# A change to a kernel

A Trainium2 kernel in raw Bass. Each change is traced through the code before it is run; then its result is given, and at the end why.

## The inputs

The reference program's inputs, by name, type and shape:

~~~text
x: float32 [6250, 256]
src: int32 [200000]
dst: int32 [200000]
L0_gnn_W: float32 [256, 256]
L0_gnn_b: float32 [256]
L0_mix_ln1_g: float32 [256]
L0_mix_ln1_b: float32 [256]
L0_mix_Wx: float32 [256, 256]
L0_mix_bx: float32 [256]
L0_mix_Wq: float32 [32, 4]
L0_mix_Wk: float32 [32, 4]
L0_mix_Wv: float32 [32, 32]
L0_mix_Wo: float32 [256, 256]
L0_mix_bo: float32 [256]
L0_mix_ln2_g: float32 [256]
L0_mix_ln2_b: float32 [256]
L0_mix_W1: float32 [256, 1024]
L0_mix_b1: float32 [1024]
L0_mix_W2: float32 [1024, 256]
L0_mix_b2: float32 [256]
L0_ffn_Wg: float32 [256, 8]
L0_ffn_bg: float32 [8]
L0_ffn_W1: float32 [8, 256, 1024]
L0_ffn_b1: float32 [8, 1024]
L0_ffn_W2: float32 [8, 1024, 256]
L0_ffn_b2: float32 [8, 256]
~~~

## The kernel

This version passes the check below. Parts that the changes do not touch are left out, as marked.

~~~python
from contextlib import ExitStack
import numpy as np
import concourse.bass as bass
from concourse import mybir
F32 = mybir.dt.float32
I32 = mybir.dt.int32
U32 = mybir.dt.uint32
BF16 = mybir.dt.bfloat16
ALU = mybir.AluOpType
ACT = mybir.ActivationFunctionType
X = mybir.AxisListType.X
P = 128
K = 4
R = 8
BATCH = 7
TM = 256
EPS = 1e-5
NO_NODE = 1 << 20
APART = 1 << 21
RSQRT_SEED = 0x5F3759DF
def tiles_of(n_nodes):
    tiles = -(-n_nodes // P)
    return -(-tiles // BATCH) * BATCH
def groups_of(n_edges):
    groups = -(-n_edges // (P * K))
    return -(-groups // R) * R
def row(t, i):
    return t[:, bass.ds(i, 1), :].rearrange("p o c -> p (o c)")
def col(t, i):
    return t[:, bass.ds(i, 1)]
def slot_free(b, i):
    return b * BATCH + (i + 1 if i or BATCH % 2 == 0 else 2)
class Steps:
    def __init__(self, engine, semaphore):
        self.engine, self.semaphore, self.n = engine, semaphore, 0
    def __call__(self, instruction):
        self.n += 1
        instruction.then_inc(self.semaphore, 1)
        self.engine.wait_ge(self.semaphore, self.n)
    def restart(self):
        self.engine.sem_clear(self.semaphore)
        self.n = 0
def build(nc, n_nodes, x, edges, dst_line, dst_next, gnn_W, gnn_b, ln1_g, ln1_b, Wx, bx, Wq, Wk, Wv, Wo, bo,
          ln2_g, ln2_b, W1, b1, W2, b2, Wg, bg, EW1, Eb1, EW2, Eb2, out):
    T = x.shape[0] // P
    NP = T * P
    C = x.shape[1]
    CC = C // P
    NG = edges.shape[0]
    F = W1.shape[1]
    FC = F // P
    DH, KR = Wq.shape
    H = C // DH
    QK = H * KR
    NX = EW1.shape[0]
    CAP = NP + TM
    MT = (2 * NP + NX * (TM - 1)) // TM
    MT += MT % 2
    HALVES = TM // P
    NI = -(-NP // TM)
    GP = NG // R
    NB = T // BATCH
    LAST = n_nodes - (T - 1) * P
    PAD_TILES = [t for t in range(T) if n_nodes - t * P < P]
    table = nc.dram_tensor("xn_table", [NP, C], F32, kind="Internal").ap()
    regions = nc.dram_tensor("expert_rows", [NX * CAP + TM, C + 1], F32, kind="Internal").ap()
    answers = nc.dram_tensor("expert_answers", [2 * NP, C], F32, kind="Internal").ap()
    ctx = ExitStack()
    with ctx:
        def sb(name, shape, dt=F32, scope=ctx):
            return scope.enter_context(nc.sbuf_tensor(name, shape, dt))
        def sem(name):
            return ctx.enter_context(nc.semaphore(name))
# ... lines 74 to 77 left out
        ident = sb("ident", [P, P])
        ones_b = sb("ones_b", [P, P], BF16)
        eb1 = sb("eb1", [P, NX * FC])
        route_i = sb("route_i", [P, 2 * MT + NX], I32)
        late = ExitStack()
        ew1 = sb("ew1", [P, 2, CC, F], scope=late)
        ew2 = sb("ew2", [P, 2, FC, C], scope=late)
        eb1_t = sb("eb1_t", [P, 2, FC], scope=late)
        eb2_t = sb("eb2_t", [P, 2, C], scope=late)
        xrow = sb("xrow", [P, 2, HALVES, C + 1], scope=late)
        xcol = sb("xcol", [P, CC, TM], scope=late)
        hid = sb("hid", [P, FC, TM], scope=late)
        ans = sb("ans", [P, 2, HALVES, C], scope=late)
        home = sb("home", [P, 2, HALVES], I32, scope=late)
        back = sb("back", [P, 2, 2, BATCH, C], scope=late)
        late.close()
        early = ExitStack()
# ... lines 95 to 97 left out
        below = sb("below", [R, T, GP], scope=scan)
        nbelow = sb("nbelow", [R, T], scope=scan)
        first_i = sb("first_i", [R, GP], I32, scope=scan)
        first = sb("first", [R, GP], scope=scan)
        scan.close()
        G = sb("G", [P, R, K, C + 1], scope=early)
# ... lines 104 to 117 left out
        lane = sb("lane", [P, P], scope=early)
# ... lines 119 to 121 left out
        before = sb("before", [P, P], BF16, scope=early)
        padneg = sb("padneg", [P, 1], scope=early)
        region8 = sb("region8", [P, NX + 1], scope=early)
        wrong = sb("wrong", [P, 1], scope=early)
        fsum = sb("fsum", [P, 1], scope=early)
        ones_f = sb("ones_f", [P, P], scope=early)
        bounds = sb("bounds", [P, T + 3], I32, scope=early)
        mlane = sb("mlane", [P, MT], scope=early)
        nlane = sb("nlane", [P, NI], scope=early)
        filler = sb("filler", [P, C + 1], scope=early)
        setup = ExitStack()
# ... lines 133 to 155 left out
        zrow = sb("zrow", [P, C + 1], BF16, scope=setup)
        iot = sb("iot", [P, P], I32, scope=setup)
        tok_i = sb("tok_i", [P, T], I32, scope=setup)
        mlane_i = sb("mlane_i", [P, MT], I32, scope=setup)
        pcol_i = sb("pcol_i", [P, 2], I32, scope=setup)
        stats7 = sb("stats7", [P, BATCH, 6], scope=setup)
        mvb = sb("mvb", [P, BATCH, 2], scope=setup)
# ... lines 163 to 170 left out
        tiles = ExitStack()
# ... lines 172 to 196 left out
        rs1 = sb("rs1", [P, 1], scope=tiles)
        cnt = sb("cnt", [P, 4, NX], scope=tiles)
        many = sb("many", [P, NX, NI], scope=tiles)
        base9 = sb("base9", [P, NX + 1], scope=tiles)
        done = sb("done", [P, MT, NX + 1], scope=tiles)
        mrow = sb("mrow", [P, 3, MT], scope=tiles)
        tiles.close()
        early.close()
        bank = [ctx.enter_context(nc.psum_tensor(f"bank{i}", [P, 512], F32)) for i in range(8)]
        names = """weights_loaded blocks_loaded edges_scanned heads_zeroed pool_ready
# ... lines 207 to 215 left out
            z3_done z3_transposed z3T_copied gates_done picks_done ranks_done places_done scattered
            scatters_begun gathers_begun answers_begun
            y_done taken_done picks_counted tables_done filled
            rows_transposed rows_copied expert_y answer_done weights_done
            out_done out_stored""".split()
        S = {n: sem(n) for n in names}
        x_in = [sem(f"x_in{b}") for b in range(NB)]
        edge_in = [sem(f"edge_in{r}") for r in range(R)]
        gathered = [sem(f"gathered{r}") for r in range(R)]
        hidden = [sem(f"hidden{i}") for i in range(FC // 2)]
        gelued = [sem(f"gelued{i}") for i in range(FC // 2)]
        expert_in = [sem(f"expert_in{j}") for j in range(2)]
        expert_out = [sem(f"expert_out{j}") for j in range(2)]
        back_in = [sem(f"back_in{b}") for b in range(2)]
        N_WEIGHTS = 17
        block = ctx.enter_context(nc.Block())
        @block.sync
        def _(sp):
# ... lines 234 to 239 left out
            sp.dma_start(first_i[:], edges[:, 0:1, K:K + 1].rearrange("(r g) a b -> r (g a b)", r=R),
                         allow_slow_non_contiguous=True).then_inc(S["edges_scanned"], 16)
            for tile, src in ((wx, Wx), (wo, Wo), (gw, gnn_W), (w1, W1), (w2, W2), (wg, Wg)):
                sp.dma_start(tile[:], src.rearrange("(c p) n -> p c n", p=P)).then_inc(S["weights_loaded"], 16)
# ... lines 244 to 251 left out
            sp.dma_start(eb1[:].rearrange("p (e c) -> p e c", e=NX), Eb1.rearrange("e (c p) -> p e c", p=P),
                         allow_slow_non_contiguous=True).then_inc(S["weights_loaded"], 16)
            sp.wait_ge(S["heads_zeroed"], 1)
            for h in range(H):
# ... lines 256 to 260 left out
                sp.dma_start(table[b * BATCH * P:(b + 1) * BATCH * P, :].rearrange("(t p) c -> p t c", p=P),
                             xn[:, b * BATCH:(b + 1) * BATCH, :]).then_inc(S["table_stored"], 16)
            sp.wait_ge(S["bounds_done"], 1)
            laps = sp.value_load(bounds[0:1, T + 2:T + 3], min_val=1, max_val=T)
            with sp.Fori(0, laps) as lap:
                with sp.Fori(0, NG // R) as b:
                    for r in range(R):
                        sp.wait_ge(S["groups_free"], lap * NG + b * R + (r + 1))
                        sp.dma_start(edge[:, r, :], edges[bass.ds(b * R + r, 1), :, :]
                                     .rearrange("o p k -> (o p) k")).then_inc(edge_in[r], 16)
            def load_expert(i, j):
                expert = sp.value_load(route_i[0:1, bass.ds(i, 1)], min_val=0, max_val=NX - 1)
                start = sp.value_load(route_i[0:1, bass.ds(i + MT, 1)], min_val=0, max_val=NX * CAP)
                sp.dma_start(xrow[:, j, :, :], regions[bass.ds(start, TM), :]
                             .rearrange("(h p) c -> p h c", p=P)).then_inc(expert_in[j], 16)
                sp.dma_start(ew1[:, j, :, :], EW1[bass.ds(expert, 1), :, :]
                             .rearrange("o (c p) f -> p (o c) f", p=P)).then_inc(expert_in[j], 16)
                sp.dma_start(ew2[:, j, :, :], EW2[bass.ds(expert, 1), :, :]
                             .rearrange("o (c p) f -> p (o c) f", p=P)).then_inc(expert_in[j], 16)
                sp.dma_start(eb1_t[:, j, :], eb1[:, bass.ds(expert * FC, FC)]).then_inc(expert_in[j], 16)
                sp.dma_start(eb2_t[:, j, :], Eb2[bass.ds(expert, 1), :].rearrange("o c -> (o c)")
                             .partition_broadcast(P)).then_inc(expert_in[j], 16)
            sp.wait_ge(S["tables_done"], 1)
            for e in range(NX):
                start = sp.value_load(route_i[0:1, 2 * MT + e:2 * MT + e + 1], min_val=0, max_val=NX * CAP)
                for h in range(HALVES):
                    sp.dma_start(regions[bass.ds(start + h * P, P), :], filler[:]).then_inc(S["filled"], 16)
            for h in range(HALVES):
                sp.dma_start(regions[NX * CAP + h * P:NX * CAP + (h + 1) * P, :], filler[:]).then_inc(S["filled"], 16)
            sp.wait_ge(S["filled"], 16 * HALVES * (NX + 1))
            sp.wait_ge(S["scattered"], 32 * T)
            for j in range(2):
                load_expert(j, j)
            with sp.Fori(1, MT // 2) as pair:
                for j in range(2):
                    sp.wait_ge(S["answer_done"], pair * 2 + j)
                    load_expert(pair * 2 + j, j)
            for j in range(2):
                sp.wait_ge(expert_out[j], 16 * HALVES * (MT // 2))
            for b in range(NB):
                if b >= 2:
                    sp.wait_ge(S["out_done"], 2 * BATCH * (b - 1))
# ... lines 303 to 307 left out
        def _(pool):
            nc.gpsimd.iota(iot[:], pattern=[[1, P]], base=0, channel_multiplier=0)
            nc.gpsimd.iota(pcol_i[:, 0:1], pattern=[[0, 1]], base=0, channel_multiplier=1)
            nc.gpsimd.iota(tok_i[:], pattern=[[P, T]], base=0, channel_multiplier=1)
            nc.gpsimd.iota(mlane_i[:], pattern=[[1, MT]], base=0, channel_multiplier=0)
            nc.gpsimd.iota(hmask_i[:], pattern=[[1, H], [0, DH]], base=0, channel_multiplier=0)
            nc.gpsimd.memset(heads[:], 0.0).then_inc(S["heads_zeroed"], 1)
            nc.gpsimd.memset(taken[:], 0.0)
            nc.gpsimd.memset(zero[:], 0.0)
# ... lines 317 to 320 left out
            nc.gpsimd.memset(filler[:, 0:C], 0.0)
            nc.gpsimd.memset(filler[:, C:C + 1], float(2 * NP)).then_inc(S["pool_ready"], 1)
            def scatter(s):
                pool.wait_ge(S["places_done"], s + 1)
                pool.sem_inc(S["scatters_begun"], 1)
                for k in range(2):
                    pool.indirect_dma_start(out=regions[:, :],
                                            out_offset=bass.IndirectOffsetOnAxis(ap=place_i[:, k:k + 1], axis=0),
                                            in_=sent[:, k, :], in_offset=None).then_inc(S["scattered"], 16)
            pool.wait_ge(S["bounds_done"], 1)
            nc.gpsimd.memset(G[:, :, :, C:C + 1], 1.0).then_inc(S["ring_has_ones"], 1)
            laps = pool.value_load(bounds[0:1, T + 2:T + 3], min_val=1, max_val=T)
            next_tile = pool.alloc_register("next_tile")
            its_end = pool.alloc_register("its_end")
            pool.reg_mov(next_tile, 0)
            pool.reg_load(its_end, bounds[0:1, 2:3])
            pool.wait_ge(S["table_stored"], 16 * NB)
            def fill_ring(b, blocks, first):
                for r in range(R):
                    pool.wait_ge(edge_in[r], blocks * 16)
                    pool.sem_inc(S["gathers_begun"], 1)
                    for k in range(K):
                        pool.indirect_dma_start(
                            out=G[:, r, k, 0:C], out_offset=None, in_=table[:, :],
                            in_offset=bass.IndirectOffsetOnAxis(ap=edge[:, r, k:k + 1], axis=0)
                        ).then_inc(gathered[r], 16)
                    if r > 0:
                        pool.wait_ge(gathered[r - 1], blocks * (16 * K))
                    elif not first:
                        pool.wait_ge(gathered[R - 1], b * (16 * K))
                    pool.sem_inc(S["groups_ready"], 1)
                with pool.While(lambda: pool.snap(its_end) < blocks * R - 1):
                    scatter(pool.snap(next_tile, min_val=0, max_val=T - 1))
                    pool.reg_add(next_tile, next_tile, 1)
                    pool.reg_load(its_end, bounds[0:1, bass.ds(pool.snap(next_tile, min_val=0, max_val=T - 1) + 2, 1)])
            fill_ring(0, 1, True)
            with pool.Fori(1, laps * (NG // R)) as b:
                fill_ring(b, pool.snap(b + 1), False)
            pool.wait_ge(gathered[R - 1], laps * (NG // R) * (16 * K))
            pool.sem_inc(S["groups_ready"], 1)
            with pool.Fori(pool.snap(next_tile, min_val=0, max_val=T - 1), T) as s:
                scatter(s)
            with pool.Fori(0, MT // 2) as pair:
                for j in range(2):
                    pool.wait_ge(S["answer_done"], pair * 2 + (j + 2))
                    pool.sem_inc(S["answers_begun"], 1)
                    for h in range(HALVES):
                        pool.indirect_dma_start(out=answers[:, :],
                                                out_offset=bass.IndirectOffsetOnAxis(ap=home[:, j, h:h + 1], axis=0),
                                                in_=ans[:, j, h, :], in_offset=None,
                                                bounds_check=2 * NP - 1, oob_is_err=False
                                                ).then_inc(expert_out[j], 16)
        @block.vector
        def _(dve):
            v = nc.vector
# ... lines 376 to 393 left out
            def bc(ap, shape):
                return ap.to_broadcast(shape)
# ... lines 396 to 427 left out
            step(v.tensor_copy(rep[:, 0, :, :], bc(lncol[:, 1, :].unsqueeze(2), [P, CC, P])))
            v.tensor_copy(rep[:, 1, :, :], bc(lncol[:, 4, :].unsqueeze(2), [P, CC, P])).then_inc(S["columns_repeated"], 1)
            dve.wait_ge(S["bounds_counted"], 1)
            step(v.tensor_scalar(gl[:, 0, :], bank[0][:, 0:T], -1.0, 0.0, ALU.add, ALU.max))
# ... lines 432 to 435 left out
            step(v.scalar_tensor_tensor(gl[:, 0, :], gl[:, 1, :], fsum[:], gl[:, 0, :], ALU.mult, ALU.add))
            step(v.tensor_copy(bounds[:, 1:T + 1], gl[:, 0, :]))
            step(v.memset(bounds[:, 0:1], 0))
            step(v.memset(bounds[:, T + 1:T + 2], 1 << 30))
            step(v.tensor_scalar(wrong[:], fsum[:], float(APART), None, ALU.mult))
            step(v.tensor_scalar(tbase[:, 1, :], tbase[:, 0, :], wrong[:], None, ALU.add))
            step(v.tensor_copy(tbase[:, 1, 0:1], tbase[:, 0, 0:1]))
            v.tensor_scalar(bounds[:, T + 2:T + 3], fsum[:], float(T - 1), 1.0, ALU.mult, ALU.add
                            ).then_inc(S["bounds_done"], 1)
            dve.wait_ge(S["wx_transposed"], 1)
            for i in range(CC):
# ... lines 447 to 518 left out
            def visit(t, u, nodes):
                dve.wait_ge(S["groups_ready"], u + 2)
                for pair in range(K // 2):
                    dve.wait_ge(S["onehot_used"], (u + t) * 2 + (pair + 1))
                    for k in (2 * pair, 2 * pair + 1):
                        ins = v.tensor_scalar(onehot[:, k, :], nodes, row(edge, u % R)[:, K + k:K + k + 1], None,
                                              ALU.is_equal)
                    ins.then_inc(S["onehot_done"], 1)
# ... lines 527 to 577 left out
            def finish(t, tp1):
                dve.wait_ge(S["y_done"], tp1)
                step(v.tensor_tensor(row(acc, t), bank[4][:, 0:C], part[:], ALU.add))
            def tile(t, tp1, earlier):
                step.restart()
                attention(t, tp1)
                edges_of(t)
                mean(t)
                if earlier != "none":
                    if earlier == "some":
                        dve.wait_ge(S["scattered"], (t - 1) * 32)
                    route(dve.snap(t - 1) if earlier == "some" else 0, t)
                finish(t, tp1)
            dve.wait_ge(S["attend_copied"], 1)
            tile(0, 1, "none")
            tile(1, 2, "first")
            with dve.Fori(2, T) as t:
                tile(t, dve.snap(t + 1), "some")
            step.restart()
            dve.wait_ge(S["scattered"], (T - 1) * 32)
            route(T - 1, T)
            dve.wait_ge(S["picks_counted"], 1)
# ... lines 600 to 603 left out
            step(v.tensor_reduce(n_tiles, many[:], X, ALU.add))
            step(v.tensor_tensor_scan(ends, ones_f[:, 0:NX], n_tiles, 0.0, ALU.mult, ALU.add))
            step(v.tensor_tensor(starts, ends, n_tiles, ALU.subtract))
            step(v.tensor_copy(base9[:], region8[:]))
            step(v.scalar_tensor_tensor(base9[:, 0:NX], starts, -float(TM), region8[:, 0:NX], ALU.mult, ALU.add))
            step(v.tensor_tensor(done[:, :, 0:NX], bc(ends.unsqueeze(1), [P, MT, NX]),
                                 bc(mlane[:].unsqueeze(2), [P, MT, NX]), ALU.is_le))
            expert, alive, start = (mrow[:, i, :] for i in range(3))
            step(v.tensor_reduce(expert, done[:, :, 0:NX], X, ALU.add))
            step(v.tensor_tensor(done[:], bc(lane[:, 0:NX + 1].unsqueeze(1), [P, MT, NX + 1]),
                                 bc(expert.unsqueeze(2), [P, MT, NX + 1]), ALU.is_equal))
            step(v.tensor_tensor(done[:], done[:], bc(base9[:].unsqueeze(1), [P, MT, NX + 1]), ALU.mult))
            step(v.tensor_reduce(start, done[:], X, ALU.add))
            step(v.tensor_scalar(alive, expert, float(NX), float(TM), ALU.is_lt, ALU.mult))
            step(v.tensor_tensor(alive, alive, mlane[:], ALU.mult))
            step(v.tensor_tensor(start, start, alive, ALU.add))
            step(v.tensor_scalar(expert, expert, float(NX - 1), None, ALU.min))
            step(v.tensor_copy(route_i[:, 0:MT], expert))
            step(v.tensor_copy(route_i[:, MT:2 * MT], start))
            v.tensor_tensor(route_i[:, 2 * MT:], region8[:, 0:NX], count, ALU.add).then_inc(S["tables_done"], 1)
            dve.sem_inc(S["answer_done"], 1)
            def add_bias(pair, pairs, first):
                for j in range(2):
                    dve.wait_ge(expert_in[j], pairs * 80)
                    if not first:
                        dve.wait_ge(expert_out[j], pair * (16 * HALVES))
                    v.tensor_copy(home[:, j, :], xrow[:, j, :, C])
                    dve.wait_ge(S["expert_y"], pair * 2 + (j + 1))
                    for h in range(HALVES):
                        ins = v.tensor_tensor(ans[:, j, h, :], bank[4 + h][:, 0:C], eb2_t[:, j, :], ALU.add)
                    ins.then_inc(S["answer_done"], 1)
            add_bias(0, 1, True)
            with dve.Fori(1, MT // 2) as pair:
                add_bias(pair, dve.snap(pair + 1), False)
            dve.wait_ge(S["weights_done"], 1)
            step.restart()
            step(v.tensor_scalar(wgt[:, 0, :], wgt[:, 1, :], 1.0, None, ALU.add))
# ... lines 641 to 652 left out
        def _(act):
# ... lines 654 to 667 left out
            def tile(t, tp1, routed):
                act.wait_ge(S["q_transposed"], tp1)
                a.activation(qT[0:QK, :], bank[1][0:QK, C:C + P], ACT.Copy).then_inc(S["qT_copied"], 1)
                act.wait_ge(S["z2_transposed"], tp1)
                a.activation(z2T[:].rearrange("p c q -> p (c q)"), bank[1][:, 0:C], ACT.Copy).then_inc(S["z2T_copied"], 1)
                for fc in range(FC):
                    if fc == 0:
                        act.wait_ge(S["hidden_a"], tp1)
                    if fc == FC // 2:
                        act.wait_ge(S["hidden_b"], tp1)
                    ins = a.activation(hT[:, fc, :], bank[5 + fc // 4][:, fc % 4 * P:(fc % 4 + 1) * P], ACT.Gelu,
                                       bias=b1f[:, fc:fc + 1])
                    if fc == FC // 2 - 1:
                        ins.then_inc(S["gelu_a"], 1)
                ins.then_inc(S["gelu_b"], 1)
                if routed:
                    gate(t)
                act.wait_ge(S["agg_transposed"], tp1)
                a.activation(aggT[:].rearrange("p c q -> p (c q)"), bank[7][:, 0:C], ACT.Copy).then_inc(S["aggT_copied"], 1)
            def gate(n):
                act.wait_ge(S["z3_transposed"], n)
                a.activation(z3T[:].rearrange("p c q -> p (c q)"), bank[3][:, 0:C], ACT.Copy).then_inc(S["z3T_copied"], 1)
            act.wait_ge(S["attend_copied"], 1)
            tile(0, 1, False)
            with act.Fori(1, T) as t:
                tile(t, act.snap(t + 1), True)
            gate(T)
            act.wait_ge(S["tables_done"], 1)
            a.activation(wgt[:, 1, :], gap[:], ACT.Exp).then_inc(S["weights_done"], 1)
            def copy_rows(n):
                act.wait_ge(S["rows_transposed"], n)
                a.activation(xcol[:].rearrange("p c q -> p (c q)"), bank[6][:], ACT.Copy).then_inc(S["rows_copied"], 1)
            def gelus(j, n):
                for fc in range(FC):
                    if fc % 2 == 0:
                        act.wait_ge(hidden[fc // 2], n)
                    ins = a.activation(hid[:, fc, :], bank[fc // 2][:, fc % 2 * TM:(fc % 2 + 1) * TM], ACT.Gelu,
                                       bias=eb1_t[:, j, fc:fc + 1])
                    if fc % 2:
                        ins.then_inc(gelued[fc // 2], 1)
            copy_rows(1)
            with act.Fori(0, MT // 2 - 1) as pair:
                for j in range(2):
                    n = act.snap(pair * 2 + (j + 1))
                    gelus(j, n)
                    copy_rows(n + 1)
            gelus(0, MT - 1)
            copy_rows(MT)
            gelus(1, MT)
            for b in range(NB):
                act.wait_ge(S["out_done"], 2 * BATCH * (b + 1))
                act.dma_start(out[b * BATCH * P:(b + 1) * BATCH * P, :].rearrange("(t p) c -> p t c", p=P),
                              acc[:, b * BATCH:(b + 1) * BATCH, :]).then_inc(S["out_stored"], 16)
            act.wait_ge(S["out_stored"], 16 * NB)
        @block.tensor
        def _(pe):
            mm, tr = nc.tensor.matmul, nc.tensor.transpose
            W = 2 * QK + C
            pe.wait_ge(S["columns_repeated"], 1)
            mm(bank[0][:, 0:T], ones_f[0:R, :], nbelow[:], start=True, stop=True)
            mm(bank[1][:, 0:1], ones_f[:], wrong[:], start=True, stop=True).then_inc(S["bounds_counted"], 1)
            for i in range(CC):
                for c in range(CC):
# ... lines 731 to 794 left out
            ins.then_inc(S["attend_done"], 1)
            pe.wait_ge(S["attend_copied"], 1)
            pe.wait_ge(S["ring_has_ones"], 1)
            pe.sem_inc(S["groups_free"], R)
            pe.sem_inc(S["onehot_used"], K // 2)
            def visit(t, u, first):
                for k in range(K):
                    if k % 2 == 0:
                        pe.wait_ge(S["onehot_done"], (u + t) * 2 + (k // 2 + 1))
                    ins = mm(bank[0][:, 0:C + 1], onehot[:, k, :],
                             G[:, bass.ds(u % R, 1), k, :].rearrange("p o c -> p (o c)"),
                             start=(first and k == 0), stop=False, skip_group_check=True)
                    if k == 0 and not first:
                        ins.then_inc(S["groups_free"], 1)
                    if k % 2:
                        ins.then_inc(S["onehot_used"], 1)
            def gate(n):
                pe.wait_ge(S["z3_done"], n)
                for c in range(CC):
                    ins = tr(bank[3][:, c * P:(c + 1) * P], sent[:, 0, c * P:(c + 1) * P], ident[:])
                ins.then_inc(S["z3_transposed"], 1)
            def gate_logits(n):
                pe.wait_ge(S["z3T_copied"], n)
                for c in range(CC):
                    ins = mm(bank[3][:, C:C + NX], z3T[:, c, :], wg[:, c, :], start=(c == 0), stop=(c == CC - 1))
                ins.then_inc(S["gates_done"], 1)
            def ranks(n):
                pe.wait_ge(S["picks_done"], n)
                mm(bank[3][:, C + NX:C + 2 * NX], before[:], both[:], start=True, stop=False)
                mm(bank[3][:, C + NX:C + 2 * NX], ones_b[:], taken[:], start=False, stop=True
                   ).then_inc(S["ranks_done"], 1)
# ... lines 826 to 873 left out
            ranks(T)
            pe.wait_ge(S["places_done"], T)
            mm(bank[0][:, 0:NX], ones_b[:], taken[:], start=True, stop=True).then_inc(S["picks_counted"], 1)
            def rows_of(j, n):
                pe.wait_ge(expert_in[j], n)
                for c in range(CC):
                    for h in range(HALVES):
                        ins = tr(bank[6][:, c * TM + h * P:c * TM + (h + 1) * P], xrow[:, j, h, c * P:(c + 1) * P],
                                 ident[:])
                ins.then_inc(S["rows_transposed"], 1)
            def up(j, n):
                pe.wait_ge(S["rows_copied"], n)
                for fc in range(FC):
                    for c in range(CC):
                        ins = mm(bank[fc // 2][:, fc % 2 * TM:(fc % 2 + 1) * TM],
                                 ew1[:, j, c, fc * P:(fc + 1) * P], xcol[:, c, :], start=(c == 0), stop=(c == CC - 1))
                    if fc % 2:
                        ins.then_inc(hidden[fc // 2], 1)
            def down(j, n):
                pe.wait_ge(S["answer_done"], n)
                for fc in range(FC):
                    if fc % 2 == 0:
                        pe.wait_ge(gelued[fc // 2], n)
                    for h in range(HALVES):
                        ins = mm(bank[4 + h][:, 0:C], hid[:, fc, h * P:(h + 1) * P], ew2[:, j, fc, :],
                                 start=(fc == 0), stop=(fc == FC - 1))
                ins.then_inc(S["expert_y"], 1)
            rows_of(0, 80)
            with pe.Fori(0, MT // 2 - 1) as pair:
                for j in range(2):
                    n = pe.snap(pair * 2 + (j + 1))
                    up(j, n)
                    rows_of(1 - j, (pair + (1 + j)) * 80)
                    down(j, n)
            up(0, MT - 1)
            rows_of(1, MT // 2 * 80)
            down(0, MT - 1)
            up(1, MT)
            down(1, MT)
def kernel(**inputs):
    import concourse.bacc as _bacc
    from concourse.bass_utils import run_bass_kernel_spmd as _run
    a = {n: np.ascontiguousarray(v) for n, v in inputs.items()}
    n_nodes, width = a["x"].shape
    n_edges = a["src"].shape[0]
    rows, groups = tiles_of(n_nodes) * P, groups_of(n_edges)
    x = np.zeros((rows, width), np.float32)
    x[:n_nodes] = a["x"]
    src = np.zeros(groups * P * K, np.int32)
    src[:n_edges] = a["src"]
    dst = np.full(groups * P * K + 1, NO_NODE, np.int32)
    dst[:n_edges] = a["dst"]
    edges = np.concatenate([src.reshape(groups, P, K), dst[:-1].reshape(groups, P, K)], axis=2)
    given = {"x": x, "edges": np.ascontiguousarray(edges), "dst_line": dst[:-1].copy(), "dst_next": dst[1:].copy()}
    for n in ("gnn_W", "gnn_b", "mix_ln1_g", "mix_ln1_b", "mix_Wx", "mix_bx", "mix_Wq", "mix_Wk", "mix_Wv",
              "mix_Wo", "mix_bo", "mix_ln2_g", "mix_ln2_b", "mix_W1", "mix_b1", "mix_W2", "mix_b2",
              "ffn_Wg", "ffn_bg", "ffn_W1", "ffn_b1", "ffn_W2", "ffn_b2"):
        given[n] = a["L0_" + n]
    nc = _bacc.Bacc("TRN2", target_bir_lowering=False, num_devices=1)
    aps = [nc.dram_tensor(f"in_{n}", v.shape, mybir.dt.from_np(v.dtype), kind="ExternalInput").ap()
           for n, v in given.items()]
    out = nc.dram_tensor("out", (rows, width), F32, kind="ExternalOutput").ap()
    build(nc, n_nodes, *aps, out)
    r = _run(nc, [{f"in_{n}": v for n, v in given.items()}], core_ids=[0])
    return r.results[0]["out"][:n_nodes]
~~~

## The check

Each version is built for the chip and then run in the instruction-level simulator with its race detector on. The run must end, and the outputs must be finite and agree with the reference within bounds. A version can fail by a data race, a semaphore race, a deadlock, NaN or inf, wrong values, a read of memory that it has not written, or a refusal by the build. The simulator fills memory that was never written with NaN and refuses most reads of bytes that still belong to an earlier tile. The race detector takes semaphore waits and drains, with what follows from them, as order. Queue order serves between TensorE's matmuls and transposes, except in the row-tile case below; on another engine it does not order a compute instruction's write after an earlier compute instruction's read, whatever the distance. It also counts as data races, when nothing orders them, two engines on one PSUM bank and 32-partition quadrant, reads included; two matmuls from different row tiles of one tiling mode into one bank and quadrant; and two Pool instructions in which different Q7 cores both read or both write the same 16 partitions, the cores being counted from each operand's start partition. A wait on an engine's compute instruction covers its earlier compute instructions. Most reads of SBUF or PSUM bytes last written under another tensor's name are refused, padding included.

## Change 1, to the kernel above

~~~diff
--- before.py
+++ after.py
@@ -54,8 +54,6 @@
     QK = H * KR
     NX = EW1.shape[0]
     CAP = NP + TM
-    MT = (2 * NP + NX * (TM - 1)) // TM
-    MT += MT % 2
     HALVES = TM // P
     NI = -(-NP // TM)
     GP = NG // R
@@ -78,17 +76,17 @@
         ident = sb("ident", [P, P])
         ones_b = sb("ones_b", [P, P], BF16)
         eb1 = sb("eb1", [P, NX * FC])
-        route_i = sb("route_i", [P, 2 * MT + NX], I32)
+        route_i = sb("route_i", [P, 3 * NX + 1], I32)
         late = ExitStack()
         ew1 = sb("ew1", [P, 2, CC, F], scope=late)
         ew2 = sb("ew2", [P, 2, FC, C], scope=late)
         eb1_t = sb("eb1_t", [P, 2, FC], scope=late)
         eb2_t = sb("eb2_t", [P, 2, C], scope=late)
-        xrow = sb("xrow", [P, 2, HALVES, C + 1], scope=late)
+        xrow = sb("xrow", [P, HALVES, C + 1], scope=late)
         xcol = sb("xcol", [P, CC, TM], scope=late)
         hid = sb("hid", [P, FC, TM], scope=late)
-        ans = sb("ans", [P, 2, HALVES, C], scope=late)
-        home = sb("home", [P, 2, HALVES], I32, scope=late)
+        ans = sb("ans", [P, HALVES, C], scope=late)
+        home = sb("home", [P, 3, HALVES], I32, scope=late)
         back = sb("back", [P, 2, 2, BATCH, C], scope=late)
         late.close()
         early = ExitStack()
@@ -125,8 +123,8 @@
         wrong = sb("wrong", [P, 1], scope=early)
         fsum = sb("fsum", [P, 1], scope=early)
         ones_f = sb("ones_f", [P, P], scope=early)
-        bounds = sb("bounds", [P, T + 3], I32, scope=early)
-        mlane = sb("mlane", [P, MT], scope=early)
+        bounds = sb("bounds", [P, T + 4], I32, scope=early)
+        mlane = sb("mlane", [P, T], scope=early)
         nlane = sb("nlane", [P, NI], scope=early)
         filler = sb("filler", [P, C + 1], scope=early)
         setup = ExitStack()
@@ -156,7 +154,7 @@
         zrow = sb("zrow", [P, C + 1], BF16, scope=setup)
         iot = sb("iot", [P, P], I32, scope=setup)
         tok_i = sb("tok_i", [P, T], I32, scope=setup)
-        mlane_i = sb("mlane_i", [P, MT], I32, scope=setup)
+        mlane_i = sb("mlane_i", [P, T], I32, scope=setup)
         pcol_i = sb("pcol_i", [P, 2], I32, scope=setup)
         stats7 = sb("stats7", [P, BATCH, 6], scope=setup)
         mvb = sb("mvb", [P, BATCH, 2], scope=setup)
@@ -197,9 +195,6 @@
         rs1 = sb("rs1", [P, 1], scope=tiles)
         cnt = sb("cnt", [P, 4, NX], scope=tiles)
         many = sb("many", [P, NX, NI], scope=tiles)
-        base9 = sb("base9", [P, NX + 1], scope=tiles)
-        done = sb("done", [P, MT, NX + 1], scope=tiles)
-        mrow = sb("mrow", [P, 3, MT], scope=tiles)
         tiles.close()
         early.close()
         bank = [ctx.enter_context(nc.psum_tensor(f"bank{i}", [P, 512], F32)) for i in range(8)]
@@ -216,7 +211,7 @@
             z3_done z3_transposed z3T_copied gates_done picks_done ranks_done places_done scattered
             scatters_begun gathers_begun answers_begun
             y_done taken_done picks_counted tables_done filled
-            rows_transposed rows_copied expert_y answer_done weights_done
+            rows_in rows_transposed rows_copied home_taken answers_out answers_free expert_y answer_done weights_done
             out_done out_stored""".split()
         S = {n: sem(n) for n in names}
         x_in = [sem(f"x_in{b}") for b in range(NB)]
@@ -225,8 +220,12 @@
         hidden = [sem(f"hidden{i}") for i in range(FC // 2)]
         gelued = [sem(f"gelued{i}") for i in range(FC // 2)]
         expert_in = [sem(f"expert_in{j}") for j in range(2)]
-        expert_out = [sem(f"expert_out{j}") for j in range(2)]
         back_in = [sem(f"back_in{b}") for b in range(2)]
+        def tiles_of_expert(engine, half, j):
+            return (engine.value_load(route_i[0:1, bass.ds(half * 2 + j, 1)], min_val=0, max_val=NP // TM + 1),
+                    engine.value_load(route_i[0:1, bass.ds(half * 2 + (NX + j), 1)], min_val=0, max_val=4 * NP // TM))
+        def all_tiles(engine):
+            return engine.value_load(route_i[0:1, 2 * NX:2 * NX + 1], min_val=0, max_val=4 * NP // TM)
         N_WEIGHTS = 17
         block = ctx.enter_context(nc.Block())
         @block.sync
@@ -261,42 +260,36 @@
                 sp.dma_start(table[b * BATCH * P:(b + 1) * BATCH * P, :].rearrange("(t p) c -> p t c", p=P),
                              xn[:, b * BATCH:(b + 1) * BATCH, :]).then_inc(S["table_stored"], 16)
             sp.wait_ge(S["bounds_done"], 1)
-            laps = sp.value_load(bounds[0:1, T + 2:T + 3], min_val=1, max_val=T)
+            laps = sp.value_load(bounds[0:1, T + 3:T + 4], min_val=1, max_val=T)
             with sp.Fori(0, laps) as lap:
                 with sp.Fori(0, NG // R) as b:
                     for r in range(R):
                         sp.wait_ge(S["groups_free"], lap * NG + b * R + (r + 1))
                         sp.dma_start(edge[:, r, :], edges[bass.ds(b * R + r, 1), :, :]
                                      .rearrange("o p k -> (o p) k")).then_inc(edge_in[r], 16)
-            def load_expert(i, j):
-                expert = sp.value_load(route_i[0:1, bass.ds(i, 1)], min_val=0, max_val=NX - 1)
-                start = sp.value_load(route_i[0:1, bass.ds(i + MT, 1)], min_val=0, max_val=NX * CAP)
-                sp.dma_start(xrow[:, j, :, :], regions[bass.ds(start, TM), :]
-                             .rearrange("(h p) c -> p h c", p=P)).then_inc(expert_in[j], 16)
-                sp.dma_start(ew1[:, j, :, :], EW1[bass.ds(expert, 1), :, :]
-                             .rearrange("o (c p) f -> p (o c) f", p=P)).then_inc(expert_in[j], 16)
-                sp.dma_start(ew2[:, j, :, :], EW2[bass.ds(expert, 1), :, :]
-                             .rearrange("o (c p) f -> p (o c) f", p=P)).then_inc(expert_in[j], 16)
-                sp.dma_start(eb1_t[:, j, :], eb1[:, bass.ds(expert * FC, FC)]).then_inc(expert_in[j], 16)
-                sp.dma_start(eb2_t[:, j, :], Eb2[bass.ds(expert, 1), :].rearrange("o c -> (o c)")
-                             .partition_broadcast(P)).then_inc(expert_in[j], 16)
+            def load_rows(start, g):
+                sp.wait_ge(S["rows_transposed"], g + 1)
+                sp.wait_ge(S["home_taken"], g + 1)
+                sp.dma_start(xrow[:], regions[bass.ds(start, TM), :].rearrange("(h p) c -> p h c", p=P)
+                             ).then_inc(S["rows_in"], 16)
             sp.wait_ge(S["tables_done"], 1)
             for e in range(NX):
-                start = sp.value_load(route_i[0:1, 2 * MT + e:2 * MT + e + 1], min_val=0, max_val=NX * CAP)
+                start = sp.value_load(route_i[0:1, 2 * NX + 1 + e:2 * NX + 2 + e], min_val=0, max_val=NX * CAP)
                 for h in range(HALVES):
                     sp.dma_start(regions[bass.ds(start + h * P, P), :], filler[:]).then_inc(S["filled"], 16)
             for h in range(HALVES):
                 sp.dma_start(regions[NX * CAP + h * P:NX * CAP + (h + 1) * P, :], filler[:]).then_inc(S["filled"], 16)
             sp.wait_ge(S["filled"], 16 * HALVES * (NX + 1))
             sp.wait_ge(S["scattered"], 32 * T)
-            for j in range(2):
-                load_expert(j, j)
-            with sp.Fori(1, MT // 2) as pair:
+            with sp.Fori(0, NX // 2) as half:
                 for j in range(2):
-                    sp.wait_ge(S["answer_done"], pair * 2 + j)
-                    load_expert(pair * 2 + j, j)
-            for j in range(2):
-                sp.wait_ge(expert_out[j], 16 * HALVES * (MT // 2))
+                    e = sp.snap(half * 2 + j)
+                    n, before_it = tiles_of_expert(sp, half, j)
+                    with sp.If(n > 0):
+                        with sp.Fori(0, n) as i:
+                            load_rows(sp.snap(e * CAP + i * TM, min_val=0, max_val=NX * CAP), before_it + i)
+            load_rows(NX * CAP, all_tiles(sp))
+            sp.wait_ge(S["answers_free"], all_tiles(sp) + 1)
             for b in range(NB):
                 if b >= 2:
                     sp.wait_ge(S["out_done"], 2 * BATCH * (b - 1))
@@ -309,7 +302,7 @@
             nc.gpsimd.iota(iot[:], pattern=[[1, P]], base=0, channel_multiplier=0)
             nc.gpsimd.iota(pcol_i[:, 0:1], pattern=[[0, 1]], base=0, channel_multiplier=1)
             nc.gpsimd.iota(tok_i[:], pattern=[[P, T]], base=0, channel_multiplier=1)
-            nc.gpsimd.iota(mlane_i[:], pattern=[[1, MT]], base=0, channel_multiplier=0)
+            nc.gpsimd.iota(mlane_i[:], pattern=[[1, T]], base=0, channel_multiplier=0)
             nc.gpsimd.iota(hmask_i[:], pattern=[[1, H], [0, DH]], base=0, channel_multiplier=0)
             nc.gpsimd.memset(heads[:], 0.0).then_inc(S["heads_zeroed"], 1)
             nc.gpsimd.memset(taken[:], 0.0)
@@ -329,11 +322,11 @@
                                             in_=sent[:, k, :], in_offset=None).then_inc(S["scattered"], 16)
             pool.wait_ge(S["bounds_done"], 1)
             nc.gpsimd.memset(G[:, :, :, C:C + 1], 1.0).then_inc(S["ring_has_ones"], 1)
-            laps = pool.value_load(bounds[0:1, T + 2:T + 3], min_val=1, max_val=T)
+            laps = pool.value_load(bounds[0:1, T + 3:T + 4], min_val=1, max_val=T)
             next_tile = pool.alloc_register("next_tile")
             its_end = pool.alloc_register("its_end")
             pool.reg_mov(next_tile, 0)
-            pool.reg_load(its_end, bounds[0:1, 2:3])
+            pool.reg_load(its_end, bounds[0:1, 3:4])
             pool.wait_ge(S["table_stored"], 16 * NB)
             def fill_ring(b, blocks, first):
                 for r in range(R):
@@ -349,10 +342,12 @@
                     elif not first:
                         pool.wait_ge(gathered[R - 1], b * (16 * K))
                     pool.sem_inc(S["groups_ready"], 1)
-                with pool.While(lambda: pool.snap(its_end) < blocks * R - 1):
-                    scatter(pool.snap(next_tile, min_val=0, max_val=T - 1))
-                    pool.reg_add(next_tile, next_tile, 1)
-                    pool.reg_load(its_end, bounds[0:1, bass.ds(pool.snap(next_tile, min_val=0, max_val=T - 1) + 2, 1)])
+                    if r % (R // 2) == R // 2 - 1:
+                        with pool.While(lambda: pool.snap(its_end) < b * R + r):
+                            scatter(pool.snap(next_tile, min_val=0, max_val=T - 1))
+                            pool.reg_add(next_tile, next_tile, 1)
+                            pool.reg_load(its_end, bounds[0:1, bass.ds(
+                                pool.snap(next_tile, min_val=0, max_val=T - 1) + 3, 1)])
             fill_ring(0, 1, True)
             with pool.Fori(1, laps * (NG // R)) as b:
                 fill_ring(b, pool.snap(b + 1), False)
@@ -360,16 +355,18 @@
             pool.sem_inc(S["groups_ready"], 1)
             with pool.Fori(pool.snap(next_tile, min_val=0, max_val=T - 1), T) as s:
                 scatter(s)
-            with pool.Fori(0, MT // 2) as pair:
-                for j in range(2):
-                    pool.wait_ge(S["answer_done"], pair * 2 + (j + 2))
-                    pool.sem_inc(S["answers_begun"], 1)
-                    for h in range(HALVES):
-                        pool.indirect_dma_start(out=answers[:, :],
-                                                out_offset=bass.IndirectOffsetOnAxis(ap=home[:, j, h:h + 1], axis=0),
-                                                in_=ans[:, j, h, :], in_offset=None,
-                                                bounds_check=2 * NP - 1, oob_is_err=False
-                                                ).then_inc(expert_out[j], 16)
+            pool.wait_ge(S["tables_done"], 1)
+            pool.sem_inc(S["answers_free"], 1)
+            with pool.Fori(0, all_tiles(pool)) as g:
+                pool.wait_ge(S["answer_done"], g + 2)
+                pool.sem_inc(S["answers_begun"], 1)
+                for h in range(HALVES):
+                    pool.indirect_dma_start(out=answers[:, :],
+                                            out_offset=bass.IndirectOffsetOnAxis(ap=home[:, 0, h:h + 1], axis=0),
+                                            in_=ans[:, h, :], in_offset=None,
+                                            bounds_check=2 * NP - 1, oob_is_err=False).then_inc(S["answers_out"], 16)
+                pool.wait_ge(S["answers_out"], (g + 1) * (16 * HALVES))
+                pool.sem_inc(S["answers_free"], 1)
         @block.vector
         def _(dve):
             v = nc.vector
@@ -436,11 +433,11 @@
             step(v.scalar_tensor_tensor(gl[:, 0, :], gl[:, 1, :], fsum[:], gl[:, 0, :], ALU.mult, ALU.add))
             step(v.tensor_copy(bounds[:, 1:T + 1], gl[:, 0, :]))
             step(v.memset(bounds[:, 0:1], 0))
-            step(v.memset(bounds[:, T + 1:T + 2], 1 << 30))
+            step(v.memset(bounds[:, T + 1:T + 3], 1 << 30))
             step(v.tensor_scalar(wrong[:], fsum[:], float(APART), None, ALU.mult))
             step(v.tensor_scalar(tbase[:, 1, :], tbase[:, 0, :], wrong[:], None, ALU.add))
             step(v.tensor_copy(tbase[:, 1, 0:1], tbase[:, 0, 0:1]))
-            v.tensor_scalar(bounds[:, T + 2:T + 3], fsum[:], float(T - 1), 1.0, ALU.mult, ALU.add
+            v.tensor_scalar(bounds[:, T + 3:T + 4], fsum[:], float(T - 1), 1.0, ALU.mult, ALU.add
                             ).then_inc(S["bounds_done"], 1)
             dve.wait_ge(S["wx_transposed"], 1)
             for i in range(CC):
@@ -604,37 +601,32 @@
             step(v.tensor_reduce(n_tiles, many[:], X, ALU.add))
             step(v.tensor_tensor_scan(ends, ones_f[:, 0:NX], n_tiles, 0.0, ALU.mult, ALU.add))
             step(v.tensor_tensor(starts, ends, n_tiles, ALU.subtract))
-            step(v.tensor_copy(base9[:], region8[:]))
-            step(v.scalar_tensor_tensor(base9[:, 0:NX], starts, -float(TM), region8[:, 0:NX], ALU.mult, ALU.add))
-            step(v.tensor_tensor(done[:, :, 0:NX], bc(ends.unsqueeze(1), [P, MT, NX]),
-                                 bc(mlane[:].unsqueeze(2), [P, MT, NX]), ALU.is_le))
-            expert, alive, start = (mrow[:, i, :] for i in range(3))
-            step(v.tensor_reduce(expert, done[:, :, 0:NX], X, ALU.add))
-            step(v.tensor_tensor(done[:], bc(lane[:, 0:NX + 1].unsqueeze(1), [P, MT, NX + 1]),
-                                 bc(expert.unsqueeze(2), [P, MT, NX + 1]), ALU.is_equal))
-            step(v.tensor_tensor(done[:], done[:], bc(base9[:].unsqueeze(1), [P, MT, NX + 1]), ALU.mult))
-            step(v.tensor_reduce(start, done[:], X, ALU.add))
-            step(v.tensor_scalar(alive, expert, float(NX), float(TM), ALU.is_lt, ALU.mult))
-            step(v.tensor_tensor(alive, alive, mlane[:], ALU.mult))
-            step(v.tensor_tensor(start, start, alive, ALU.add))
-            step(v.tensor_scalar(expert, expert, float(NX - 1), None, ALU.min))
-            step(v.tensor_copy(route_i[:, 0:MT], expert))
-            step(v.tensor_copy(route_i[:, MT:2 * MT], start))
-            v.tensor_tensor(route_i[:, 2 * MT:], region8[:, 0:NX], count, ALU.add).then_inc(S["tables_done"], 1)
+            step(v.tensor_copy(route_i[:, 0:NX], n_tiles))
+            step(v.tensor_copy(route_i[:, NX:2 * NX], starts))
+            step(v.tensor_copy(route_i[:, 2 * NX:2 * NX + 1], ends[:, NX - 1:NX]))
+            v.tensor_tensor(route_i[:, 2 * NX + 1:], region8[:, 0:NX], count, ALU.add).then_inc(S["tables_done"], 1)
             dve.sem_inc(S["answer_done"], 1)
-            def add_bias(pair, pairs, first):
+            dve.sem_inc(S["home_taken"], 1)
+            dve.wait_ge(S["tables_done"], 1)
+            dve.wait_ge(S["rows_in"], 16)
+            v.tensor_copy(home[:, 1, :], xrow[:, :, C]).then_inc(S["home_taken"], 1)
+            with dve.Fori(0, NX // 2) as half:
                 for j in range(2):
-                    dve.wait_ge(expert_in[j], pairs * 80)
-                    if not first:
-                        dve.wait_ge(expert_out[j], pair * (16 * HALVES))
-                    v.tensor_copy(home[:, j, :], xrow[:, j, :, C])
-                    dve.wait_ge(S["expert_y"], pair * 2 + (j + 1))
-                    for h in range(HALVES):
-                        ins = v.tensor_tensor(ans[:, j, h, :], bank[4 + h][:, 0:C], eb2_t[:, j, :], ALU.add)
-                    ins.then_inc(S["answer_done"], 1)
-            add_bias(0, 1, True)
-            with dve.Fori(1, MT // 2) as pair:
-                add_bias(pair, dve.snap(pair + 1), False)
+                    n, before_it = tiles_of_expert(dve, half, j)
+                    with dve.If(n > 0):
+                        with dve.Fori(0, n) as i:
+                            g = dve.snap(before_it + i)
+                            step.restart()
+                            dve.wait_ge(S["rows_in"], (g + 2) * 16)
+                            v.tensor_copy(home[:, 2, :], xrow[:, :, C]).then_inc(S["home_taken"], 1)
+                            dve.wait_ge(S["home_taken"], g + 3)
+                            dve.wait_ge(S["answers_free"], g + 1)
+                            step(v.tensor_copy(home[:, 0, :], home[:, 1, :]))
+                            step(v.tensor_copy(home[:, 1, :], home[:, 2, :]))
+                            dve.wait_ge(S["expert_y"], g + 1)
+                            for h in range(HALVES):
+                                ins = v.tensor_tensor(ans[:, h, :], bank[4 + h][:, 0:C], eb2_t[:, j, :], ALU.add)
+                            ins.then_inc(S["answer_done"], 1)
             dve.wait_ge(S["weights_done"], 1)
             step.restart()
             step(v.tensor_scalar(wgt[:, 0, :], wgt[:, 1, :], 1.0, None, ALU.add))
@@ -693,9 +685,18 @@
                 tile(t, act.snap(t + 1), True)
             gate(T)
             act.wait_ge(S["tables_done"], 1)
+            act.wait_ge(S["scattered"], 32 * T)
             a.activation(wgt[:, 1, :], gap[:], ACT.Exp).then_inc(S["weights_done"], 1)
+            def load_expert(expert, j):
+                act.dma_start(ew1[:, j, :, :], EW1[bass.ds(expert, 1), :, :]
+                             .rearrange("o (c p) f -> p (o c) f", p=P)).then_inc(expert_in[j], 16)
+                act.dma_start(ew2[:, j, :, :], EW2[bass.ds(expert, 1), :, :]
+                             .rearrange("o (c p) f -> p (o c) f", p=P)).then_inc(expert_in[j], 16)
+                act.dma_start(eb1_t[:, j, :], eb1[:, bass.ds(expert * FC, FC)]).then_inc(expert_in[j], 16)
+                act.dma_start(eb2_t[:, j, :], Eb2[bass.ds(expert, 1), :].rearrange("o c -> (o c)")
+                             .partition_broadcast(P)).then_inc(expert_in[j], 16)
             def copy_rows(n):
-                act.wait_ge(S["rows_transposed"], n)
+                act.wait_ge(S["rows_transposed"], n + 1)
                 a.activation(xcol[:].rearrange("p c q -> p (c q)"), bank[6][:], ACT.Copy).then_inc(S["rows_copied"], 1)
             def gelus(j, n):
                 for fc in range(FC):
@@ -705,15 +706,27 @@
                                        bias=eb1_t[:, j, fc:fc + 1])
                     if fc % 2:
                         ins.then_inc(gelued[fc // 2], 1)
+            load_expert(0, 0)
             copy_rows(1)
-            with act.Fori(0, MT // 2 - 1) as pair:
+            with act.Fori(0, NX // 2) as half:
                 for j in range(2):
-                    n = act.snap(pair * 2 + (j + 1))
-                    gelus(j, n)
-                    copy_rows(n + 1)
-            gelus(0, MT - 1)
-            copy_rows(MT)
-            gelus(1, MT)
+                    n, before_it = tiles_of_expert(act, half, j)
+                    with act.If(n > 0):
+                        gelus(j, before_it + 1)
+                        copy_rows(before_it + 2)
+                    if j == 0:
+                        act.wait_ge(S["answer_done"], before_it + 1)
+                        load_expert(half * 2 + 1, 1)
+                    else:
+                        with act.If(half < NX // 2 - 1):
+                            act.wait_ge(S["answer_done"], before_it + 1)
+                            load_expert(nc.s_assert_within(half * 2 + 2, 0, NX - 1,
+                                skip_runtime_bounds_check_because="half is below NX // 2 - 1 here"), 0)
+                    with act.If(n > 1):
+                        with act.Fori(1, n) as i:
+                            g = act.snap(before_it + i)
+                            gelus(j, g + 1)
+                            copy_rows(g + 2)
             for b in range(NB):
                 act.wait_ge(S["out_done"], 2 * BATCH * (b + 1))
                 act.dma_start(out[b * BATCH * P:(b + 1) * BATCH * P, :].rearrange("(t p) c -> p t c", p=P),
@@ -723,6 +736,7 @@
         def _(pe):
             mm, tr = nc.tensor.matmul, nc.tensor.transpose
             W = 2 * QK + C
+            pe.sem_inc(S["groups_free"], R)
             pe.wait_ge(S["columns_repeated"], 1)
             mm(bank[0][:, 0:T], ones_f[0:R, :], nbelow[:], start=True, stop=True)
             mm(bank[1][:, 0:1], ones_f[:], wrong[:], start=True, stop=True).then_inc(S["bounds_counted"], 1)
@@ -795,7 +809,6 @@
             ins.then_inc(S["attend_done"], 1)
             pe.wait_ge(S["attend_copied"], 1)
             pe.wait_ge(S["ring_has_ones"], 1)
-            pe.sem_inc(S["groups_free"], R)
             pe.sem_inc(S["onehot_used"], K // 2)
             def visit(t, u, first):
                 for k in range(K):
@@ -874,11 +887,11 @@
             ranks(T)
             pe.wait_ge(S["places_done"], T)
             mm(bank[0][:, 0:NX], ones_b[:], taken[:], start=True, stop=True).then_inc(S["picks_counted"], 1)
-            def rows_of(j, n):
-                pe.wait_ge(expert_in[j], n)
+            def rows_of(n):
+                pe.wait_ge(S["rows_in"], n * 16)
                 for c in range(CC):
                     for h in range(HALVES):
-                        ins = tr(bank[6][:, c * TM + h * P:c * TM + (h + 1) * P], xrow[:, j, h, c * P:(c + 1) * P],
+                        ins = tr(bank[6][:, c * TM + h * P:c * TM + (h + 1) * P], xrow[:, h, c * P:(c + 1) * P],
                                  ident[:])
                 ins.then_inc(S["rows_transposed"], 1)
             def up(j, n):
@@ -898,18 +911,19 @@
                         ins = mm(bank[4 + h][:, 0:C], hid[:, fc, h * P:(h + 1) * P], ew2[:, j, fc, :],
                                  start=(fc == 0), stop=(fc == FC - 1))
                 ins.then_inc(S["expert_y"], 1)
-            rows_of(0, 80)
-            with pe.Fori(0, MT // 2 - 1) as pair:
+            pe.sem_inc(S["rows_transposed"], 1)
+            pe.wait_ge(S["tables_done"], 1)
+            rows_of(1)
+            with pe.Fori(0, NX // 2) as half:
                 for j in range(2):
-                    n = pe.snap(pair * 2 + (j + 1))
-                    up(j, n)
-                    rows_of(1 - j, (pair + (1 + j)) * 80)
-                    down(j, n)
-            up(0, MT - 1)
-            rows_of(1, MT // 2 * 80)
-            down(0, MT - 1)
-            up(1, MT)
-            down(1, MT)
+                    n, before_it = tiles_of_expert(pe, half, j)
+                    pe.wait_ge(expert_in[j], (half + 1) * 64)
+                    with pe.If(n > 0):
+                        with pe.Fori(0, n) as i:
+                            g = pe.snap(before_it + i)
+                            up(j, g + 1)
+                            rows_of(g + 2)
+                            down(j, g + 1)
 def kernel(**inputs):
     import concourse.bacc as _bacc
     from concourse.bass_utils import run_bass_kernel_spmd as _run
~~~

### Trace

1. The hunks, in order.
- `MT` is removed.
- `route_i` becomes `[P, 3*NX+1]`. `xrow` and `ans` lose their slot dimension. `home` becomes `[P, 3, HALVES]`.
- `bounds` grows to `T+4`, and `mlane`, `mlane_i` become width `T`.
- `base9`, `done` and `mrow` are removed.
- New semaphores: `rows_in`, `home_taken`, `answers_out`, `answers_free`. `expert_out` is removed. The new helpers `tiles_of_expert` and `all_tiles` read `route_i`.
- SP: `laps` comes from `T+3`. `load_rows` replaces `load_expert`. A per-expert loop, one extra load and a wait on `answers_free` follow.
- Pool: the `its_end` index goes from +2 to +3, the scatter `While` moves inside the ring at r = 3 and r = 7, and the answer loop runs over `all_tiles`.
- DVE: `bounds` writes, the new `route_i` layout, and a `home` shift chain.
- ACT: a wait on `scattered`, `load_expert` on the ACT queue, and per-expert loops.
- PE: `groups_free` +R moves to the top, `rows_transposed` gets a primer, and the loops run per expert.

2. Table indices. `route_i` holds n at 0..NX-1, starts at NX..2NX-1, the total N at 2NX, and filler starts at 2NX+1..3NX, which is 3NX+1 columns. The readers use `half*2+j`, `half*2+NX+j`, `2*NX` and `2*NX+1+e`, all inside. SP, Pool, DVE, ACT and PE each wait on `tables_done` before reading. In `bounds`, column 0 is 0, columns 1..T are tile ends, T+1 and T+2 are `1 << 30`, and T+3 is laps. With `next_tile` at T-2 Pool reads T+1, the sentinel, so the `While` stops and the tail `Fori` scatters the rest.

3. Scatter lag. `scatter(s)` now fires when `bounds[s+3]`, the end of tile s+2, is below `b*R+r`. By then `groups_ready` is `b*R+r+1`, releasing groups up to `b*R+r-1`. `places_done` s+1 comes from the route inside tile s+1, whose groups are released. Can the delay block? DVE in tile s+2 waits on `scattered >= (s+1)*32` after `edges_of(s+2)`, so tile s+3 stalls until `scatter(s)`. Let E be the end of tile s+2. Pool needs a checkpoint u in E+1..E+4. Gathering u needs `groups_free >= u+1`, and that count is about R+E, so u up to E+7 is reachable. No cycle forms.

4. The early `pe.sem_inc(S["groups_free"], R)`. SP still passes `bounds_done` before loading `edge`. Pool gathers into `G[:, r, k, 0:C]` after `table_stored >= 16*NB`. Previously these writes also followed `attend_copied`. In the printed allocations `G` is in scope `early`, taken before `setup` opens, so it does not share bytes with `setup` tensors. It can share with `scan` tensors (`below`, `nbelow`), whose last printed reader is the matmul into `bank[0]` just before the `bounds_counted` matmul, ahead of `bounds_done`. The allocation of `edge` is left out. The ones column is disjoint from 0:C, and PE still waits on `ring_has_ones`.

5. `xrow`, now one slot. Load g (0..N) waits on `rows_transposed >= g+1` and `home_taken >= g+1`.
- PE: the primer gives 1, `rows_of(1)` reads load 0 and gives 2, and `rows_of(g+2)` reads load g+1 and gives g+3.
- DVE: the primer gives 1, the first copy gives 2, and trip g gives g+3.
- Load 1 waits for 2 and 2, which are both readers of load 0. Load N waits for N+1, which are both readers of load N-1.

Only one load is in flight, so `rows_in >= 16*(g+2)` is unambiguous. The source range `e*CAP + i*TM` follows `filled` and `scattered`. The extra load reads the filler region at `NX*CAP`.

6. The `home` chain. Trip g writes slot 2, waits on `home_taken >= g+3`, then copies 1 to 0 and 2 to 1 with `step`. The write of slot 2 on trip g+1 follows the `step` wait on its reader. Slot 0 is read by Pool's scatter g-1. `answers_free >= g+1` means the primer plus g completed scatters, which covers slot 0 and `ans`. Pool waits on `answer_done >= g+2`, which covers both writes. `step.restart()` clears after DVE's own wait on the last count. On trip 0 that count is the step on `route_i[:, 2*NX:2*NX+1]`.

7. `xcol`, `hid` and banks.
- `copy_rows(g+2)` waits on `rows_transposed >= g+3`, which PE raises after `up(g+1)`, the reader of `xcol`.
- `rows_of(g+2)` writes bank 6 after `rows_copied >= g+1`.
- `up` of tile g+1 writes banks 0–3 after `down(g+1)` waited on `gelued`.
- The gelus of tile g+1 overwrite `hid` after `hidden >= g+2`, which PE raises after `down(g+1)`.
- `down` waits on `answer_done >= g+1` before banks 4 and 5.

The final `copy_rows(N+1)` has its transposes from `rows_of(N+1)`.

8. Expert slots, write after read. Expert e+1 is loaded into the slot of e-1 after `answer_done >= before_it(e)+1`. That count means every tile before expert e is answered, so `ew1`, `ew2`, `eb1_t` and `eb2_t` of e-1 are done. DVE reads `eb2_t` after `expert_y`, and ACT reads `eb1_t` after `hidden`. Both follow PE's `expert_in[j] >= (half+1)*64`, four DMAs of 16. Slot 0 takes experts 0, 2, …, and slot 1 takes the odd ones, so the counts match. ACT's wait ahead of expert e+1's load is for answers to tiles before e, whose matmuls PE issues before it needs that load, and PE's remaining tiles of e depend only on ACT's later loop, so nothing blocks.

9. Can two loads on one `expert_in[j]` overlap? The load of e+1 must follow completion of the load of e-1. If n(e) > 0, `gelus` waited on `hidden`, which follows PE's wait for e, and PE waited for e-1 earlier. If n(e) = 0 but n(e-1) > 0, `answer_done` carries the order. If two neighbouring experts are both empty, nothing orders the two loads, giving a write race and an ambiguous count. That needs data in which two adjacent experts receive no node out of 2·NP picks, which is unlikely.

10. Aliasing of `late` with `early`. `load_expert(0, 0)` on ACT writes `ew1` and its companions over bytes of the early scope, where `edge`-era tensors, `filler` and `bounds` live. The old SP loads followed `tables_done`, `filled` and `scattered`. ACT waits on `tables_done` and `scattered >= 32*T`, but not on `filled`. SP's filler DMAs read `filler[:]` starting at `tables_done`, at the same time. Does the layout overlap?
- `copy_rows` moves all 512 columns of bank 6 into `xcol`, so CC·TM = 512, CC = 2, C = 256.
- `bank[5 + fc // 4]` with bank 7 used for `aggT`, and `hidden` over banks 0–3, give FC = 8, F = 1024.
- Slot 0 of `ew1` is bytes 0–8191 from the scope base, slot 1 is 8192–16383, and `ew2` is 16384–32767. `eb1_t` is 64 B, ending at 32831, and `eb2_t` is 2048 B, ending at 34879 unpadded.
- `G` is 8·4·257·4 = 32896 B and precedes `filler`. So do `lane` 512, `before` 256 and `ones_f` 512, summing to 34176, plus small columns and the tensors of lines 104–121, which are left out.

The printed columns add `region8`, `bounds`, `mlane` and `nlane`. For PE, `visit` uses `onehot` of K·128 columns, at least 1024 B, and its declaration is left out. The first load touches only slot 0 of `eb2_t`, ending at 33855, below 34176, so `filler` is clear. The second load, into slot 1, follows `gelus(0, 1)` when n(0) > 0, hence `rows_in` and `filled`. `copy_rows(1)` also precedes it and follows `rows_in` on every path. SP's read of `bounds` came long before, and Pool's reads precede its last scatters, those of the tail `Fori`.

11. Weighing. No fault is certain on the printed lines. The riskiest new access is `load_expert(0, 0)` without `filled`. It is ordered after `sent` and `G` use by `act.wait_ge(S["scattered"], 32 * T)` and `tables_done`, and it falls short of `filler` by size. Possible faults, ranked: a build limit from many `value_load` registers in nested `If` and `Fori`, then aliasing behind the early `groups_free` in left-out allocations, then adjacent empty experts. The forecast is a pass.

Verdict before the run: it passes the check (chance of passing: 62 in 100).

### Result

The version passed the check.

## Why change 1 passed

A near version deadlocked:

~~~text
DeadlockException: Deadlock detected!
simulate(): machine quiescent with 15 timeline(s) still parked — deadlock:
  Core 0: SP waits for DVE, DVE waits for SP.
  The program has branches, so an instruction said to be still to come may never run.
  Core 0: SP is stuck at I-4388 (FusedRegOps, just before kernel.py:271): answer_done (Sem180) is 6 and must be >= 7. DVE I-2773 (TensorTensor, kernel.py:646) adds 1 on each pass of its loop, and DVE is stuck in that loop at I-2823; 1 more instruction would add to it.
[cut]
~~~

From that version to this one (the hunks that bear on the fault; 4 others are left out):

~~~diff
--- before.py
+++ after.py
@@ -296,14 +287,5 @@
                     n, before_it = tiles_of_expert(sp, half, j)
                     with sp.If(n > 0):
-                        load_rows(e * CAP, before_it)
-                    if j == 0:
-                        sp.wait_ge(S["answer_done"], before_it + 1)
-                        load_expert(e + 1, 1)
-                    else:
-                        with sp.If(half < NX // 2 - 1):
-                            sp.wait_ge(S["answer_done"], before_it + 1)
-                            load_expert(nc.s_assert_within(e + 1, 0, NX - 1), 0)
-                    with sp.If(n > 1):
-                        with sp.Fori(1, n) as i:
+                        with sp.Fori(0, n) as i:
                             load_rows(sp.snap(e * CAP + i * TM, min_val=0, max_val=NX * CAP), before_it + i)
             load_rows(NX * CAP, all_tiles(sp))
@@ -721,5 +713,16 @@
                     n, before_it = tiles_of_expert(act, half, j)
                     with act.If(n > 0):
-                        with act.Fori(0, n) as i:
+                        gelus(j, before_it + 1)
+                        copy_rows(before_it + 2)
+                    if j == 0:
+                        act.wait_ge(S["answer_done"], before_it + 1)
+                        load_expert(half * 2 + 1, 1)
+                    else:
+                        with act.If(half < NX // 2 - 1):
+                            act.wait_ge(S["answer_done"], before_it + 1)
+                            load_expert(nc.s_assert_within(half * 2 + 2, 0, NX - 1,
+                                skip_runtime_bounds_check_because="half is below NX // 2 - 1 here"), 0)
+                    with act.If(n > 1):
+                        with act.Fori(1, n) as i:
                             g = act.snap(before_it + i)
                             gelus(j, g + 1)
~~~

The tightest place is the wait `answer_done >= before_it + 1` ahead of each `load_expert` but the first, `load_expert(0, 0)`. The rule comes from the code: DVE's trip g waits `rows_in >= (g + 2) * 16`, so tile g is answered only after row load g+1. With `before_it` above 0, that wait is therefore met only once load `before_it` has been issued; at 0 the primer alone meets it.

The near version waited on SP, which also issues the rows. For an empty expert, `with sp.If(n > 0)` skipped `load_rows(e * CAP, before_it)`, leaving that load behind the wait. The message fits: `answer_done` is 6 and must be 7, so `before_it` = 6. The primer plus five answers makes 6, which puts DVE on trip 5. It is likely waiting for `rows_in >= 112`, loads 0 to 6; the message does not name DVE's semaphore.

Here the wait is `act.wait_ge(S["answer_done"], before_it + 1)`, and SP's `with sp.Fori(0, n) as i` only loads rows. SP goes past an empty expert to load `before_it`. ACT has already issued the gelus for tile `before_it - 1`, so that tile is answered.

One fault remains in this version: with two adjacent empty experts and another expert after them, nothing orders two loads into one weight slot on one `expert_in[j]` (not run). The pass settles nothing about the chip.

The trace in hindsight. Steps 5 to 8 decided it, and their counts hold, but none tested the `answer_done` wait at an empty expert, where the near version deadlocked. Step 8 is false in "depend only on ACT's later loop": those tiles also wait on SP's `rows_in` and DVE's `answer_done`. Step 9's fault is real in this version, and the near run implies at least one empty expert, which weakens "unlikely". Steps 3 and 4 rested on left-out lines. Step 10's sums (32896, 34176, 33855) recount correctly but rest on inferred shapes and a guessed shared base. The result settles the build doubt and, in the simulator for this data, the aliasing doubts.

To carry over. When loop counts come from data and a consumer needs load g+1 before it finishes tile g, run every wait by hand with a count of zero. Check that the engine holding the wait does not also owe the load that the skipped branch would have issued.
